# A change to a kernel

A Trainium2 kernel in raw Bass. Each change is traced through the code before it is run; then its result is given, and at the end why.

## The inputs

The reference program's inputs, by name, type and shape:

~~~text
x: float32 [2, 512, 128]
ctx_1024: float32 [2, 154, 128]
mask_BxS2_bk0: bool [2, 154]
mask_BxS_ik0: int32 [2, 512]
L0_xattn_Wq: float32 [32, 128]
L0_xattn_bq: float32 [32]
L0_xattn_Wk: float32 [32, 128]
L0_xattn_bk: float32 [32]
L0_xattn_Wo: float32 [128, 1024]
L0_xattn_bo: float32 [128]
L0_ffn_ln1_w: float32 [128]
L0_ffn_ln1_b: float32 [128]
L0_ffn_ln2_w: float32 [128]
L0_ffn_ln2_b: float32 [128]
L0_ffn_conv_w: float32 [128, 1, 3]
L0_ffn_attn_w: float32 [128, 384]
L0_ffn_proj_w: float32 [128, 128]
L0_ffn_router_w: float32 [128, 4]
L0_ffn_expert_wv: float32 [4, 128, 1024]
L0_ffn_expert_proj: float32 [4, 512, 128]
L1_xattn_Wq: float32 [128, 1024]
L1_xattn_Wkv: float32 [128, 2048]
L1_xattn_Wout: float32 [1024, 128]
L1_xattn_bout: float32 [128]
L1_ffn_Win: float32 [128, 64]
L1_ffn_bin_: float32 [64]
L1_ffn_W1: float32 [64, 16]
L1_ffn_b1: float32 [64, 16]
L1_ffn_W2: float32 [64, 16]
L1_ffn_b2: float32 [64]
L1_ffn_Wout: float32 [64, 128]
L1_ffn_bout: float32 [128]
~~~

## The kernel

This version passes the check below. Parts that the changes do not touch are left out, as marked.

~~~python
from contextlib import ExitStack
import numpy as np
import concourse.bass as bass
from concourse import mybir
F32 = mybir.dt.float32
BF16 = mybir.dt.bfloat16
I32 = mybir.dt.int32
U8 = mybir.dt.uint8
ALU = mybir.AluOpType
ACT = mybir.ActivationFunctionType
AX = mybir.AxisListType
P = 128
B, T, D = 2, 512, 128
QT = T // P
NT = B * QT
KEYS = 154
KM, KR = 128, 26
KPAD = 160
HA, HDA = 8, 4
HB, HDB = 16, 8
HC, HDC = 16, 64
GH = 8
BANK_HEADS = ((0, 3), (3, 6), (6, 8))
UW = GH * KEYS
BLK = GH + GH // 4
E, FF = 4, 512
FC = FF // P
SLOTS = QT + E - 1
NS = B * SLOTS
NEG = -1.0e30
EPS = 1.0e-5
LEAST = -3.0e38
ROW1 = 8
MASK_NEG = 1.0e6
M1 = 64
ROWS = 96
SPLIT = 9 * HDB
SHIFT = SPLIT + 3
HG = 4
(V_LN1W, V_LN1B, V_LN2W, V_LN2B, V_CONV, V_W1, V_B1, V_W2, V_BIN, V_B2, V_BQ, V_BK, V_HM) = (
    0, 1, 2, 3, 4, 7, 15, 23, 31, 32, 33, 34, 35)
V_N = 43
R_BO, R_BOUT1, R_BOUT2, R_RANK, R_N = 0, 1, 2, 3, 4
class Own:
    def __init__(self, eng, sem):
        self.eng, self.sem, self.n = eng, sem, 0
    def __call__(self, ins):
        ins.then_inc(self.sem, 1)
        self.n += 1
    def wait(self):
        self.eng.wait_ge(self.sem, self.n)
class Carve:
    def __init__(self, tensor):
        self.t, self.at = tensor, 0
    def f32(self, cols, rows=P):
        a = self.t[0:rows, self.at:self.at + cols]
        self.at += cols
        return a
    def bf16(self, cols, rows=P):
        return self.f32(cols // 2, rows).bitcast(BF16)
def program(nc, t_in, out):
    ctx = ExitStack()
    with ctx:
        def sb(name, shape, dt=F32):
            return ctx.enter_context(nc.sbuf_tensor(name, shape, dt))
        def sem(name):
            return ctx.enter_context(nc.semaphore(name))
        X = sb("X", [P, NT, D])
        U = sb("U", [P, NT, D])
        XN = sb("XN", [P, NT, D])
        XT = sb("XT", [P, B, T])
        HT = sb("HT", [P, B, T + 2])
# ... lines 73 to 91 left out
        urec = sb("urec", [P, 3, GH])
        mB = sb("mB", [P, B, HB, QT])
        nmf = sb("nmf", [HB * QT, 3, P])
        nm3 = sb("nm3", [HB * QT, B, 3, P], BF16)
        rB = sb("rB", [P, 2, HB])
        lg = sb("lg", [P, 4, NT, E])
        mx = sb("mx", [P, 2, NT])
        chosen = sb("chosen", [P, B, QT + 1, E], BF16)
        beforeb = sb("beforeb", [P, P], BF16)
        fullk = sb("fullk", [P, E, QT])
        slotk = sb("slotk", [P, SLOTS, E - 1])
        lower = sb("lower", [P, 2 * E, E * QT])
        over = sb("over", [P, E, QT])
# ... lines 105 to 108 left out
        pos = sb("pos", [P, B, QT], I32)
        past = sb("past", [P, SLOTS, E - 1])
        slotw = sb("slotw", [P, SLOTS, E - 1])
        slot_ef = sb("slot_ef", [P, 1])
        slot_e = sb("slot_e", [P, B, 1], I32)
        zrow = sb("zrow", [P, D])
        rw = sb("rw", [P, E])
        b2r = sb("b2r", [M1, P])
        wout2 = sb("wout2", [P, D])
        WW = sb("WW", [P, GH, D])
# ... lines 119 to 132 left out
        vT = c.f32(4 * B * KPAD).rearrange("p (r n) -> p r n", r=4)
        assert c.at <= 7632
        c = Carve(cw)
        vaug = c.f32(B * QT * HB * 32).rearrange("p (b t h m) -> p b t h m", b=B, t=QT, h=HB)
        yg = c.f32(4 * T).rearrange("p (g q) -> p g q", g=4)
        yn = c.f32(QT * D).rearrange("p (t d) -> p t d", t=QT)
        yT = c.f32(T).rearrange("p (t q) -> p t q", t=QT)
        BIGW = 22000
        big = sb("big", [P, BIGW])
        c = Carve(big)
        Pt = [c.f32(UW).rearrange("p (h k) -> p h k", h=GH) for _ in range(3)]
        PN = [c.f32(BLK * P) for _ in range(2)]
        PT = [c.f32(BLK * P).rearrange("p (n q) -> p n q", n=BLK) for _ in range(2)]
# ... lines 146 to 148 left out
        vwAr = c.f32(B * 2 * D).rearrange("p (b g o) -> p b g o", b=B, g=2)
        woT = c.f32(HA * D)
        at = c.at
        wk4, wq4 = c.f32(P), c.f32(P)
        zeroA = big[:, at:c.at]
        wqA = c.f32(D, HA * HDA)
        wk4_own, wq4_own = (w.rearrange("p (g r) -> p g r", g=4)[:, :, 0:ROW1] for w in (wk4, wq4))
        own4 = c.f32(2 + HA)
        hm4, e4, s4, b4, r4 = c.f32(2), c.f32(1), c.f32(1), c.f32(1), c.f32(1)
        mask_words = c.f32(B * KEYS // 4).bitcast(I32)
        masku = mask_words.bitcast(U8).rearrange("p (b k) -> p b k", b=B)
        assert c.at <= BIGW, c.at
        c = Carve(big)
        ks, qs = [], []
        for b in range(B):
            ks.append(c.bf16(HB * T, SHIFT).rearrange("p (h t) -> p h t", h=HB))
            qs.append(c.bf16(HB * T, SHIFT).rearrange("p (h t) -> p h t", h=HB))
        at = c.at
        qk = c.f32(2 * T).rearrange("p (s t) -> p s t", s=2)
        tsin = c.f32(2 * T).rearrange("p (s t) -> p s t", s=2)
        P3 = c.bf16(2 * 3 * T).rearrange("p (s a t) -> p s a t", s=2, a=3)
        assert c.at <= BIGW, c.at
        c.at = at
        PTb = c.f32(8 * T).rearrange("p (n q) -> p n q", n=8)
        assert c.at <= BIGW, c.at
        c = Carve(big)
        wv = c.f32(E * 2 * FF).rearrange("p (e n) -> p e n", e=E)
        c.at = HB * T - E * FC * D
        pj = c.f32(E * FC * D).rearrange("p (e f d) -> p e f d", e=E, f=FC)
        c.at = HB * T
        sg = c.f32(2 * FF).rearrange("p (r f) -> p r f", r=2)
        G = c.f32(2 * FF).rearrange("p (r f) -> p r f", r=2)
        WS = c.f32(2 * 2 * FF).rearrange("p (r n) -> p r n", r=2)
        YS = c.f32(B * SLOTS * D).rearrange("p (b s d) -> p b s d", b=B, s=SLOTS)
        assert c.at <= 2 * HB * T
        c.at = 2 * HB * T + 8 * T
        XS = c.f32(SLOTS * D).rearrange("p (s d) -> p s d", s=SLOTS)
        assert c.at <= BIGW, c.at
        XST = [HC2[:].rearrange("p b t -> p (b t)"), HT[:].rearrange("p b t -> p (b t)")]
        c = Carve(big)
        c.at = 3 * UW + 4 * BLK * P
        sT = c.f32(B * T)
        RJ = c.f32(GH * B * T).rearrange("p (j t) -> p j t", j=GH)
        inner = c.f32(2 * B * T).rearrange("p (r t) -> p r t", r=2)
        assert c.at <= BIGW, c.at
        PS = ctx.enter_context(nc.psum_tensor("PS", [P, 8, 512], F32))
        scr_qk = nc.dram_tensor("scr_qk", (B, 2, SPLIT, HB, T), BF16, kind="Internal").ap()
        scr_x = [nc.dram_tensor(f"scr_x{b}", (SLOTS * P, D), F32, kind="Internal").ap() for b in range(B)]
        scr_y = [nc.dram_tensor(f"scr_y{b}", (SLOTS * P, D), F32, kind="Internal").ap() for b in range(B)]
        F_UNIT = (3, 6, 9)
        F_QKV = (14,30)
        F_LN = 26
        F_LATE = 32
        F_VALUES = 42
        F_BETWEEN = 46
        def prec_jobs():
            for c in range(HC // 2 + 1):
                if c < HC // 2:
                    yield "k", c, 2
                    yield "v", c, 1
# ... lines 209 to 219 left out
        PREC = list(prec_jobs())
        def fold_bank(n):
            if n < F_LATE:
                return n % 3
            return 6 + n % 2 if n < F_BETWEEN else 7 - n % 2
        for b in range(B):
            PREC.insert(F_QKV[b], ("xv", b, 1))
        N_PREC = sum(j[2] for j in PREC)
        ld_x = [sem(f"ld_x{b}") for b in range(B)]
        ld_a, ld_wq, ld_wo, ld_mask, ld_vec, ld_cst, ld_rows, ld_c, ld_b, ld_moe, ld_d = (sem(n) for n in (
            "ld_a", "ld_wq", "ld_wo", "ld_mask", "ld_vec", "ld_cst", "ld_rows", "ld_c", "ld_b", "ld_moe", "ld_d"))
        zeroed = sem("zeroed")
        onesb_ready = sem("onesb_ready")
        zeroedC = sem("zeroedC")
        LNS = ("a", "u", "b", "m", "c", "d")
# ... lines 235 to 256 left out
        scr_written = [sem(f"scr_written{b}") for b in range(B)]
        stack_ready = [[sem(f"stack_ready{b}_{g}") for g in range(HB // HG)] for b in range(B)]
        ones_ready = sem("ones_ready")
        s_mm, s_max = sem("s_mm"), sem("s_max")
# ... lines 261 to 264 left out
        st_mm, st_exp, st_masked, av_step, yg_ready = sem("st_mm"), sem("st_exp"), sem("st_masked"), sem("av_step"), sem("yg_ready")
        y_turned, y_norm, yT_mm, yT_ready, proj_mm, attn_added = (sem(n) for n in (
            "y_turned", "y_norm", "yT_mm", "yT_ready", "proj_mm", "attn_added"))
        logit_mm, routed = sem("logit_mm"), sem("routed")
        chosen_ready, rank_mm, placed = sem("chosen_ready"), sem("rank_mm"), sem("placed")
        slots_zeroed = sem("slots_zeroed")
        scattered = [sem(f"scattered{b}") for b in range(B)]
# ... lines 272 to 274 left out
        slot_turned, slot_T = sem("slot_turned"), sem("slot_T")
        hid_mm, val_mm, gate_ready, g_ready, moe_mm, y_ready, moe_added = (sem(n) for n in (
            "hid_mm", "val_mm", "gate_ready", "g_ready", "moe_mm", "y_ready", "moe_added"))
        w_ready = sem("w_ready")
        cb_mm, cb_ready, b2_ready, inner_ready, ww_ready = (sem(n) for n in (
            "cb_mm", "cb_ready", "b2_ready", "inner_ready", "ww_ready"))
# ... lines 281 to 284 left out
        UNITS = {"A": NT, "C": 2 * NT}
        PER = {"A": 1, "C": 2}
        LN_BANK = 7
        R_AT, R_COLS = 64, (QT + 1) * E
        Q4_BANK = (2, 7)
        LN_B_BANK = (3, LN_BANK)
        T_BANK = {"A": 4, "C": 3}
        OUT_BANK = {"A": 7, "C": 6}
        SHIFTS = {"A": 2, "C": 3}
        Z_OWN, Z_CTX, Z_EARLY, Z_WOUT, Z_SLOT, Z_ALL = 1, 2, 5, 6, 8, 15 + SLOTS
        PARTS = ((0, QT), (QT, NT - 1), (NT - 1, NT))
        S_BANK = (7, 1, 0)
        SUM_PARTS = ((0, QT), (QT, NT - 2))
        PIECES = (((0, 2), 2), ((2, 4), 3), ((6, 7), 5), ((7, 8), 6), ((4, 6), 4))
        SUM_PIECES = ((0, 1), (4,))
        DIRECT = {1: 2, 2: 3}
        J_JOIN = GH - 2
        J_FIRST = 2
        J_EARLY1 = 6
        J_EARLY = 4
        J_LATE = 7
        J_DIRECT = 3
        Y_BANK = (4, 5, 6, 4)
        M_TURN = 32 + 1
        M_MERGE = 32 + 6
        S_MAX = (64 - M_MERGE) // 2
        S_TAIL = 17
        S_LN = 21
        S_RANK = 24
        SLOT_PARTS = ((0, QT), (QT, SLOTS))
        N_LNM, N_RANK, N_LNC = 2, 3, SLOTS + 2
        U_LNC, U_LND = 2 * QT - 1, 2 * QT + 6
        PREA = [(kind, b, k) for b in range(B) for kind, k in (("vw", 0), ("vw", 1), ("vr", 0))]
        def max_parts(m):
            if m < M_MERGE:
                return [((0, 1), 2 * (m % 3), s_mm, s_max, m + 1)]
            k = 2 * (m - M_MERGE)
            return [((j,), 5 + (k + j) % 3, s1_mm, s1_max, k + j + 1) for j in range(2)]
        def y_bank(n):
            return 5 - n % 2
        def slot_bank(b, part):
            return 6 if b and part else LN_BANK
        def av_bank(b, g):
            return 4 + g % 2 if b else 4
        ident = cst[:, 0, :]
        identb, mask_qk, mask_kq = cstb[:, 0, :], cstb[:, 1, :], cstb[:, 2, :]
        block = ctx.enter_context(nc.Block())
        @block.sync
        def _(sp):
            i = t_in
            sp.dma_start(ctxT[:, :, 0:KEYS], i["ctxT"]).then_inc(ld_a, 16)
            sp.dma_start(cst[:], i["consts"]).then_inc(ld_cst, 16)
            sp.wait_ge(zeroed, Z_OWN)
            sp.dma_start(wk4_own, i["A_WkT"].rearrange("p (g r) -> p g r", g=4)).then_inc(ld_a, 16)
            sp.dma_start(wqA, i["A_Wq"]).then_inc(ld_wq, 16)
            for g in range(2):
                sp.dma_start(own4[32 * g:32 * g + 32], i["vec"][8 * g:8 * g + 32, V_BQ:V_N]).then_inc(ld_own, 16)
# ... lines 342 to 357 left out
            for b in range(B):
                sp.dma_start(scr_x[b].rearrange("(s p) d -> p s d", p=P),
                             zrow[:].unsqueeze(1).to_broadcast([P, SLOTS, D])).then_inc(slots_zeroed, 16)
            for j in range(2):
                sp.dma_start(win2[:, 64 * j:64 * j + 64], i["D_Win"]).then_inc(ld_d, 16)
# ... lines 363 to 365 left out
            for b in range(B):
                sp.dma_start(ks[b][SPLIT:SHIFT].rearrange("r h t -> r (h t)").rearrange("r (n p) -> r n p", p=P),
                             onesb[0:3].unsqueeze(1).to_broadcast([3, HB * T // P, P])).then_inc(ones_ready, 16)
            for b in range(B):
                for a in range(3):
# ... lines 371 to 375 left out
                sp.wait_ge(scr_written[b], 16 * 6)
                for g in range(HB // HG):
                    hs = slice(HG * g, HG * g + HG)
                    sp.dma_start(ks[b][0:SPLIT, hs, :], scr_qk[b, 1, :, hs, :]).then_inc(stack_ready[b][g], 16)
# ... lines 380 to 386 left out
            sp.wait_ge(st_mm, 32)
            sp.dma_start(wv, i["wv"].rearrange("e p n -> p e n")).then_inc(ld_moe, 16)
            sp.dma_start(pj, i["pj"].rearrange("e (f p) d -> p e f d", p=P)).then_inc(ld_moe, 16)
            for b in range(B):
                sp.wait_ge(scattered[b], 16 * QT)
# ... lines 392 to 394 left out
            for b in range(B):
                sp.wait_ge(y_ready, SLOTS * (b + 1))
                sp.dma_start(scr_y[b].rearrange("(s p) d -> p s d", p=P), YS[:, b]).then_inc(slots_stored[b], 16)
            for k, ((lo, hi), _) in enumerate(PIECES):
# ... lines 399 to 402 left out
        def _(pool):
# ... lines 404 to 410 left out
            def ln_rsqrt(name, seqs=range(B), tiles=None):
                for b in seqs:
                    pool.wait_ge(ln_var[name], b + 1)
                    s = slice(*(tiles or (b * QT, b * QT + QT)))
                    pool.tensor_tensor(rstd[:, s], ve[:, s], minus_half[:, s], ALU.pow).then_inc(ln_rstd[name], 1)
# ... lines 416 to 434 left out
            pool.iota(fullk[:], [[0, E], [P, QT]], base=0, channel_multiplier=0, allow_small_or_imprecise_dtypes=True).then_inc(zeroed, 1)
            pool.iota(slotk[:], [[1, SLOTS], [0, E - 1]], base=0, channel_multiplier=0, allow_small_or_imprecise_dtypes=True).then_inc(zeroed, 1)
            for s in range(SLOTS):
                pool.memset(slotw[:, s, :], float(E ** s)).then_inc(zeroed, 1)
# ... lines 439 to 459 left out
            def scatter(b):
                pool.wait_ge(placed, b + 1)
                pool.wait_ge(slots_zeroed, 16 * B)
                for t in range(QT):
                    pool.indirect_dma_start(scr_x[b], bass.IndirectOffsetOnAxis(ap=pos[:, b, t:t + 1], axis=0),
                                            XN[:, QT * b + t, :], None).then_inc(scattered[b], 16)
            def gather(b, tiles=range(QT)):
                pool.wait_ge(slots_stored[b], 16)
                for t in tiles:
                    pool.indirect_dma_start(XN[:, QT * b + t, :], None, scr_y[b],
                                            bass.IndirectOffsetOnAxis(ap=pos[:, b, t:t + 1], axis=0)).then_inc(gathered[b], 16)
            for n in range(2 * 16):
                s, pair = divmod(n, 2)
# ... lines 473 to 482 left out
            pool.wait_ge(ln_rstd["c"], 1)
            pool.wait_ge(val_mm, NS)
            pool.memset(PN[0][:, GH * P:BLK * P], 0.0).then_inc(zeroedC, 1)
            def second_blocks():
                pool.wait_ge(unit_norm["C"], 2)
                pool.wait_ge(moe_mm, NS)
                pool.memset(PN[1][:, GH * P:BLK * P], 0.0).then_inc(zeroedC, 1)
                pool.wait_ge(zeroedC, 2)
# ... lines 491 to 496 left out
        def _(dve):
            own = Own(dve, own_dve)
            tile = lambda n: slice(n, n + 1)
            def ln_stats(name, src, b, ready, tiles=None):
                ready()
                lo, hi = tiles or (b * QT, b * QT + QT)
                for n in range(lo, hi):
                    own(dve.bn_stats(stats[:, n, :], src[:, n, :]))
                own.wait()
                for n in range(lo, hi):
                    own(dve.bn_aggr(mv[:, n, :], stats[:, n, :]))
                own.wait()
                s = slice(lo, hi)
                dve.tensor_scalar(ve[:, s], mv[:, s, 1], EPS, None, ALU.add).then_inc(ln_var[name], 1)
            def ln_apply(name, src, dst, b, tiles=None):
                dve.wait_ge(ln_rstd[name], b + 1)
                for n in range(*(tiles or (b * QT, b * QT + QT))):
                    dve.tensor_scalar(dst[:, n, :], src[:, n, :], mv[:, n, 0:1], rstd[:, tile(n)],
                                      ALU.subtract, ALU.mult).then_inc(ln_norm[name], 1)
# ... lines 516 to 569 left out
            def add_tile(st, n):
                dve.wait_ge(tile_mm[st], n + 1)
                dve.tensor_tensor(X[:, n, :], PS[:, OUT_BANK[st], 0:D], X[:, n, :], ALU.add).then_inc(tile_added[st], 1)
# ... lines 573 to 589 left out
            def keys_by_head():
                dve.wait_ge(k4_mm, 1)
                dve.wait_ge(ld_mask, 16)
                for j in range(2):
                    own(dve.tensor_scalar(K4[:, :, j, :], PS[:, 0, 0:B * KEYS].rearrange("p (b k) -> p b k", b=B),
                                          own4[:, 1:2], hm4[:, j:j + 1], ALU.add, ALU.mult))
                own.wait()
                for j in range(2):
                    dve.scalar_tensor_tensor(K4[:, :, j, :], masku, r4, K4[:, :, j, :], ALU.mult, ALU.add).then_inc(k4_ready, 1)
            def x_plus(b, row):
                s = slice(QT * b, QT * b + QT)
                own(dve.tensor_tensor(X[:, s, :], X[:, s, :], row.unsqueeze(1).to_broadcast([P, QT, D]), ALU.add))
                own.wait()
            def constants():
                dve.wait_ge(ld_rows, 32)
                for b in range(B):
                    x_plus(b, rowv[:, R_BO, :])
                dve.tensor_scalar(beforeb[:], cst[:, 1, :], 0.0, None, ALU.is_lt).then_inc(consts_ready, 1)
                dve.tensor_copy(cstb[:], cst[:]).then_inc(consts_ready, 1)
                own(dve.tensor_copy(rowbias[:], maskx[:]))
                own.wait()
                own(dve.tensor_scalar(rowbias[:], rowbias[:], -1.0, 1.0, ALU.mult, ALU.add))
                own.wait()
                own(dve.tensor_scalar(rowbias[:], rowbias[:], -MASK_NEG, None, ALU.mult))
# ... lines 614 to 616 left out
            def ln_u_stats(b):
                ln_stats("u", X, b, lambda: dve.wait_ge(tile_added["A"], QT * b + QT))
            def ln_b_stats(b):
                ln_apply("u", X, U, b)
                ln_stats("b", U, b, lambda: dve.wait_ge(ln_norm["u"], QT * b + QT))
            def convolve(b):
                dve.wait_ge(ln_T["b"], b + 1)
                dve.wait_ge(zeroed, Z_ALL)
                h = HT[:, b, :]
                o = HC2[:, b, :]
                own(dve.tensor_scalar(o, h[:, 0:T], vec[:, V_CONV:V_CONV + 1], None, ALU.mult))
                own.wait()
                own(dve.scalar_tensor_tensor(o, h[:, 1:T + 1], vec[:, V_CONV + 1:V_CONV + 2], o, ALU.mult, ALU.add))
                own.wait()
                dve.scalar_tensor_tensor(o, h[:, 2:T + 2], vec[:, V_CONV + 2:V_CONV + 3], o,
                                         ALU.mult, ALU.add).then_inc(conv_ready, 1)
            def rotate(b):
                dve.wait_ge(ld_b, 64)
                for s in range(2):
                    dve.wait_ge(qkv_mm, 4 * b + 2 * s + 2)
                    own(dve.tensor_tensor(qk[:, s], PS[:, 3 + 2 * s, :], cossin[:, 0], ALU.mult))
                    own(dve.tensor_tensor(tsin[:, s], PS[:, 4 + 2 * s, :], cossin[:, 1], ALU.mult))
                own.wait()
                dve.tensor_tensor(qk, qk, tsin, ALU.add).then_inc(qk_ready, 1)
            def split_first():
                dve.wait_ge(qk_ready, 1)
                dve.tensor_copy(P3[:, :, 0, :], qk).then_inc(part_ready[0], 1)
                dve.wait_ge(part_ready[0], 1)
                own(dve.tensor_tensor(qk, qk, P3[:, :, 0, :], ALU.subtract))
                own.wait()
                dve.tensor_copy(P3[:, :, 1, :], qk).then_inc(part_ready[0], 1)
                dve.wait_ge(part_ready[0], 2)
                dve.tensor_tensor(P3[:, :, 2, :], qk, P3[:, :, 1, :], ALU.subtract).then_inc(part_ready[0], 1)
# ... lines 650 to 662 left out
            def split_maxima(b):
                dve.wait_ge(m_turned, b + 1)
                mt = PS[0:HB * QT, 6, 0:P]
                own(dve.tensor_scalar(nmf[:, 0], mt, -1.0, None, ALU.mult))
                own.wait()
                dve.tensor_copy(nm3[:, b, 0], nmf[:, 0]).then_inc(m_part[b], 1)
                dve.wait_ge(m_part[b], 1)
                own(dve.tensor_tensor(nmf[:, 1], nmf[:, 0], nm3[:, b, 0], ALU.subtract))
                own.wait()
                dve.tensor_copy(nm3[:, b, 1], nmf[:, 1]).then_inc(m_part[b], 1)
                dve.wait_ge(m_part[b], 2)
                dve.tensor_tensor(nm3[:, b, 2], nmf[:, 1], nm3[:, b, 1], ALU.subtract).then_inc(m_part[b], 1)
            def maximum(m):
                b, n = divmod(m, 32)
                hp, qt = divmod(n, QT)
                for heads, bank, mm_done, max_done, count in max_parts(m):
                    k = len(heads)
                    h = 2 * hp + heads[0]
                    dve.wait_ge(mm_done, count)
                    dve.tensor_reduce(mB[:, b, h:h + k, qt], PS[:, bank:bank + k, 0:(qt + 1) * P],
                                      AX.X, ALU.max).then_inc(max_done, 1)
            def copy_outputs(b, groups):
                for g in groups:
                    dve.wait_ge(av_step, QT * (4 * b + g + 1))
                    if b:
                        dve.wait_ge(y_turned, QT * b)
                    dve.tensor_copy(yg[:, g, :], PS[:, av_bank(b, g), :]).then_inc(yg_ready, 1)
            def normalise_outputs(b):
                for qt in range(QT):
                    n = QT * b + qt
                    dve.wait_ge(y_turned, n + 1)
                    yv = PS[:, Y_BANK[qt], :].rearrange("p (h m) -> p h m", h=HB)
                    own(dve.reciprocal(rB[:, n % 2, :].unsqueeze(2), yv[:, :, HDB:HDB + 1]))
                    own.wait()
                    if b:
                        dve.wait_ge(yT_mm, b)
                    dve.tensor_tensor(yn[:, qt].rearrange("p (h d) -> p h d", h=HB), yv[:, :, 0:HDB],
                                      rB[:, n % 2, :].unsqueeze(2).to_broadcast([P, HB, HDB]), ALU.mult).then_inc(y_norm, 1)
            def add_attention(b):
                dve.wait_ge(proj_mm, b + 1)
                s = slice(QT * b, QT * b + QT)
                dve.tensor_tensor(U[:, s, :], PS[:, 5, :].rearrange("p (t d) -> p t d", t=QT), U[:, s, :],
                                  ALU.add).then_inc(attn_added, 1)
            def x_plus_u(b):
                s = slice(QT * b, QT * b + QT)
                own(dve.tensor_tensor(X[:, s, :], X[:, s, :], U[:, s, :], ALU.add))
                own.wait()
            def route(b):
                s = slice(QT * b, QT * b + QT)
                dve.wait_ge(logit_mm, b + 1)
                L = PS[:, 6, b * QT * E:(b + 1) * QT * E].rearrange("p (n e) -> p n e", e=E)
# ... lines 714 to 727 left out
            def place_rows(b):
                dve.wait_ge(rank_mm, b + 1)
                R = PS[:, 6, R_AT + b * R_COLS:R_AT + (b + 1) * R_COLS].rearrange("p (t e) -> p t e", e=E)
# ... lines 731 to 748 left out
                own(dve.tensor_copy(slot_e[:, b], slot_ef[:]))
                dve.tensor_copy(pos[:, b], posf[:]).then_inc(placed, 1)
            def fold_last():
                dve.wait_ge(ld_d, 64)
                for j in range(GH):
                    dve.tensor_scalar(WW[:, j, :], wout2[:], vec[:, V_W2 + j:V_W2 + j + 1], None, ALU.mult).then_inc(ww_ready, 1)
                dve.tensor_scalar(b2r[:], ones[0:M1, :], vec[0:M1, V_B2:V_B2 + 1], None, ALU.mult).then_inc(b2_ready, 1)
                dve.wait_ge(cb_mm, 1)
                dve.tensor_tensor(cbias[:], PS[:, LN_BANK, 0:D], rowv[:, R_BOUT2, :], ALU.add).then_inc(cb_ready, 1)
            def ln_m(b):
                ln_stats("m", U, b, lambda: dve.wait_ge(attn_added, b + 1))
                x_plus_u(b)
                dve.wait_ge(v_ready, 3 * B)
                ln_apply("m", U, XN, b)
            def gates(n):
                dve.wait_ge(gate_ready, n + 1)
                dve.wait_ge(val_mm, n + 1)
                if n >= 2:
                    dve.wait_ge(moe_mm, n - 1)
                dve.tensor_tensor(G[:, n % 2], sg[:, n % 2], PS[:, 2 * (n % 2) + 1, :], ALU.mult).then_inc(g_ready, 1)
            def keep_slot(n):
                b, i = divmod(n, SLOTS)
                dve.wait_ge(moe_mm, n + 1)
                dve.tensor_copy(YS[:, b, i], PS[:, y_bank(n), 0:D]).then_inc(y_ready, 1)
            def add_experts(b):
                dve.wait_ge(gathered[b], 16 * QT)
                s = slice(QT * b, QT * b + QT)
                dve.tensor_tensor(X[:, s, :], X[:, s, :], XN[:, s, :], ALU.add).then_inc(moe_added, 1)
# ... lines 777 to 822 left out
            def ln_c_stats():
                add_experts(1)
                ln_stats("c", X, 1, lambda: dve.wait_ge(moe_added, B))
            def ln_c_second():
                ln_apply("c", X, XN, 1)
                dve.wait_ge(ln_norm["c"], NT)
                x_plus(1, rowv[:, R_BOUT1, :])
            def ln_d_first():
                ln_apply("d", X, XN, 0)
                dve.wait_ge(ln_norm["d"], QT)
                dve.wait_ge(cb_ready, 1)
                x_plus(0, cbias[:])
# ... lines 835 to 841 left out
                def part(i):
                    i.then_inc(inner_ready, 1)
# ... lines 844 to 857 left out
            def add_last(pieces):
                for k in pieces:
                    (lo, hi), bank = PIECES[k]
                    dve.wait_ge(ffn_mm, k + 1)
                    dve.tensor_tensor(X[:, lo:hi, :], PS[:, bank, 0:(hi - lo) * D].rearrange("p (t d) -> p t d", d=D),
                                      X[:, lo:hi, :], ALU.add).then_inc(ffn_added, 1)
# ... lines 864 to 878 left out
        def _(act):
            def copy(dst, src, scale=1.0):
                return act.activation(dst, src, ACT.Copy, scale=scale)
            def ln_out(name, dst, w=None, bias=None, seqs=range(B)):
                for b in seqs:
                    act.wait_ge(ln_turned[name], b + 1)
                    bank = LN_B_BANK[b] if name == "b" else LN_BANK
                    if w is None:
                        copy(dst[:, b, :], PS[:, bank, :]).then_inc(ln_T[name], 1)
                    else:
                        act.activation(dst[:, b, :], PS[:, bank, :], ACT.Identity,
                                       scale=w, bias=bias).then_inc(ln_T[name], 1)
# ... lines 891 to 907 left out
            def copy_A(m0, m1):
                for m in range(m0, m1):
                    kind, b, k = PREA[m]
                    bank = 4 + m % 3
                    act.wait_ge(preA_mm, m + 1)
                    if kind == "vw":
                        copy(vwAm[:, b, 512 * k:512 * k + 512], PS[:, bank, :]).then_inc(preA_act, 1)
                    else:
                        copy(vwAr[:, b].rearrange("p g o -> p (g o)"), PS[:, bank, 0:2 * D]).then_inc(preA_act, 1)
            def queries_A(b):
                act.wait_ge(s4_ready, 1)
                act.wait_ge(q4_mm, b + 1)
                act.activation(Q4[:, b, :], PS[:, Q4_BANK[b], :], ACT.Identity, scale=s4, bias=b4).then_inc(q4_ready, 1)
            def copy_C(n0, n1):
                for n in range(n0, n1):
# ... lines 923 to 925 left out
                    if kind == "k":
                        if n == 0:
                            act.wait_ge(zeroed, Z_ALL)
                        for j in range(2):
                            r = slice(64 * j, 64 * j + 64)
                            copy(kz[r, i % 2, j, :], PS[r, bank, 0:B * KEYS], float(HDC) ** -0.5).then_inc(preC_act, 1)
                    elif kind == "v":
                        copy(vT[:, i % 4, :], PS[:, bank, 0:B * KPAD]).then_inc(preC_act, 1)
                    elif kind == "kk":
                        copy(kkC[:, :, i * KEYS:(i + 1) * KEYS],
                             PS[:, bank, 0:B * KEYS].rearrange("p (b k) -> p b k", b=B)).then_inc(preC_act, 1)
                    elif kind == "vw":
                        g, b = i
                        copy(vwCm[:, b, 512 * g:512 * g + 512], PS[:, bank, :]).then_inc(preC_act, 1)
                    elif kind == "vr":
                        g, b = i
                        copy(vwCr[:, b, g, :], PS[:, bank, 0:D]).then_inc(preC_act, 1)
                    else:
                        copy(XN[:, QT * i:QT * i + QT, :].rearrange("p t d -> p (t d)"), PS[:, bank, :]).then_inc(preC_act, 1)
            x_t = t_in["x"].rearrange("b (t p) d -> p b t d", p=P)
            for b in range(B):
# ... lines 947 to 954 left out
            def first_copies():
                queries_A(1)
                copy_A(2, 4)
            units("A", {0: first_copies, 1: lambda: copy_A(4, len(PREA)),
                        NT: lambda: copy_C(0, F_UNIT[0]),
                        NT + 1: lambda: copy_C(F_UNIT[0], F_UNIT[1])})
            ln1 = (vec[:, V_LN1W:V_LN1W + 1], vec[:, V_LN1B:V_LN1B + 1])
            ln_out("b", HT[:, :, 2:T + 2], *ln1, seqs=(0,))
            copy_C(F_UNIT[1], F_LN)
            ln_out("b", HT[:, :, 2:T + 2], *ln1, seqs=(1,))
            copy_C(F_LN, F_VALUES)
            act.wait_ge(preC_act, sum(j[2] for j in PREC[:F_VALUES]))
            for b in range(B):
                v = vaug[:, b].rearrange("p t h m -> p (t h) m")
                copy(v[:, :, 0:HDB], XN[:, QT * b:QT * b + QT, :].rearrange("p t (h d) -> p (t h) d", h=HB)).then_inc(v_ready, 1)
                copy(v[:, :, HDB:HDB + 1], ones[:, 0:QT * HB].unsqueeze(2)).then_inc(v_ready, 1)
                copy_C(F_VALUES + 2 * b, F_VALUES + 2 * b + 1)
                copy(v[:, :, HDB + 1:32], ones[:, 0:32 - HDB - 1].unsqueeze(1).to_broadcast([P, QT * HB, 32 - HDB - 1]),
                     0.0).then_inc(v_ready, 1)
                copy_C(F_VALUES + 2 * b + 1, F_VALUES + 2 * b + 2)
            copy_C(F_VALUES + 2 * B, len(PREC))
            act.wait_ge(scr_written[B - 1], 16 * 6)
            def turn_outputs(b):
                act.wait_ge(yT_mm, b + 1)
                copy(yT[:].rearrange("p t q -> p (t q)"), PS[:, LN_BANK, :]).then_inc(yT_ready, 1)
            ln2 = (vec[:, V_LN2W:V_LN2W + 1], vec[:, V_LN2B:V_LN2B + 1])
            def slots_out(b, part):
                lo, hi = SLOT_PARTS[part]
                act.wait_ge(slot_turned, len(SLOT_PARTS) * b + part + 1)
                act.activation(XST[b][:, lo * P:hi * P], PS[:, slot_bank(b, part), 0:(hi - lo) * P], ACT.Identity,
                               scale=ln2[0], bias=ln2[1]).then_inc(slot_T, 1)
            for n in range(B * 4 * QT * 2):
                s, pair = divmod(n, 2)
                w = T - P * (s % QT)
                act.wait_ge(st_mm, n + 1)
                if s >= 2:
                    act.wait_ge(av_step, s - 1)
                slot = 4 * (s % 2) + 2 * pair
                act.activation(PTb[:, slot:slot + 2, 0:w], PS[:, 2 * pair:2 * pair + 2, 0:w], ACT.Exp,
                               scale=float(HDB) ** -0.5).then_inc(st_exp, 1)
                if n == 2 * S_TAIL + 1:
                    turn_outputs(0)
                if n == 2 * S_LN + 1:
                    ln_out("m", XT, *ln2, seqs=(0,))
            wv_flat = wv.rearrange("p e n -> p (e n)")
            expert_of = []
            def load_experts(b):
                act.wait_ge(placed, b + 1)
                packed = act.value_load(slot_e[0:1, b, 0:1], min_val=0, max_val=E ** SLOTS - 1)
                for t in range(SLOTS):
                    expert_of.append(act.snap((packed >> (2 * t)) & (E - 1)))
            def copy_weights(n):
                if n >= 2:
                    act.wait_ge(val_mm, n - 1)
                for half in range(2):
                    copy(WS[:, n % 2, half * FF:half * FF + FF],
                         wv_flat[:, bass.ds(expert_of[n] * (2 * FF) + half * FF, FF)]).then_inc(w_ready, 1)
            load_experts(0)
            act.wait_ge(ld_moe, 32)
            copy_weights(0)
            for part in range(len(SLOT_PARTS)):
                slots_out(0, part)
            copy_weights(1)
            turn_outputs(1)
            for n in range(NS):
                act.wait_ge(hid_mm, n + 1)
                if n >= 2:
                    act.wait_ge(g_ready, n - 1)
                act.activation(sg[:, n % 2], PS[:, 2 * (n % 2), :], ACT.Silu).then_inc(gate_ready, 1)
                if n + 2 < SLOTS or SLOTS <= n < NS - 2:
                    copy_weights(n + 2)
                if n == N_LNM:
                    ln_out("m", XT, *ln2, seqs=(1,))
                if n == SLOTS - 1:
                    load_experts(1)
                    copy_weights(n + 1)
                    for part in range(len(SLOT_PARTS)):
                        slots_out(1, part)
                    copy_weights(n + 2)
                elif n == N_LNC + 2:
                    ln_out("c", XT, seqs=(0,))
            def ln_d_out(b):
                lo, hi = PARTS[b]
                act.wait_ge(ln_turned["d"], b + 1)
                copy(XT[:].rearrange("p b t -> p (b t)")[:, lo * P:hi * P], PS[:, LN_BANK, 0:(hi - lo) * P]).then_inc(ln_T["d"], 1)
            def inner_input(b):
                lo, hi = PARTS[b]
                act.wait_ge(s_in_mm, b + 1)
                act.activation(sT[:, lo * P:hi * P], PS[:, S_BANK[b], 0:(hi - lo) * P], ACT.Identity,
                               bias=vec[:, V_BIN:V_BIN + 1]).then_inc(s_in_ready, 1)
                act.wait_ge(s_in_ready, b + 1)
            def inner_units(b, js):
                c = slice(PARTS[b][0] * P, PARTS[b][1] * P)
                for j in js:
                    act.activation(RJ[:, j, c], sT[:, c], ACT.Relu, scale=vec[:, V_W1 + j:V_W1 + j + 1],
                                   bias=vec[:, V_B1 + j:V_B1 + j + 1]).then_inc(relu_ready, 1)
            def first_inner():
                inner_input(0)
                inner_units(0, range(J_FIRST))
# ... lines 1054 to 1066 left out
        def _(pe):
            def mm(o, lhsT, rhs, start=True, stop=True):
                return pe.matmul(o, lhsT, rhs, start=start, stop=stop)
            def hold_clock(bank, n):
                for _ in range(n):
                    mm(PS[:, bank, :].rearrange("p (a n) -> p a n", a=4), onesb[:],
                       onesb[:].unsqueeze(1).to_broadcast([P, 4, P]))
            def turn(name, src, seqs=range(B)):
                for b in seqs:
                    bank = LN_B_BANK[b] if name == "b" else LN_BANK
                    pe.wait_ge(ln_norm[name], QT * b + QT)
                    if b:
                        pe.wait_ge(ln_T[name], b)
                    for t in range(QT):
                        i = pe.transpose(PS[:, bank, t * P:t * P + P], src[:, QT * b + t, :], ident)
                    i.then_inc(ln_turned[name], 1)
            def weigh_values(st, v, vwm, vwr):
# ... lines 1084 to 1086 left out
                pe.wait_ge(unit_PT[st], v + 1)
                if hg == 0 and n >= 1:
                    pe.wait_ge(tile_added[st], n)
                elif st == "A":
                    pe.wait_ge(q4_ready, B)
                for k in range(BLK):
# ... lines 1093 to 1097 left out
                    i = mm(PS[:, OUT_BANK[st], 0:D], PT[v % 2][:, k, :], w,
                           start=hg == 0 and k == 0, stop=hg == per - 1 and k == BLK - 1)
                if hg == per - 1:
                    i.then_inc(tile_mm[st], 1)
# ... lines 1102 to 1133 left out
            def units_C(kk, vwm, vwr, between, scored):
                n_u, per = UNITS["C"], PER["C"]
                for u in range(n_u + 3):
                    if u < n_u:
# ... lines 1138 to 1141 left out
                        for k, (h0, h1) in enumerate(BANK_HEADS):
# ... lines 1143 to 1147 left out
                            elif k == 2:
                                pe.wait_ge(gate_ready, NS)
                            mm(o, XT[:, b, t * P:t * P + P], kk[:, b, at:at + w]).then_inc(scores_mm["C"], 1)
                    if u in scored:
                        scored[u]()
# ... lines 1153 to 1179 left out
            def queries_A(b):
                pe.wait_ge(wq_ready, 1)
                pe.wait_ge(ln_T["a"], b + 1)
                mm(PS[:, Q4_BANK[b], :], wq4, XT[:, b, :]).then_inc(q4_mm, 1)
# ... lines 1184 to 1241 left out
            def first_gap():
                fold_A(0, 2)
                turn("a", XN, (1,))
            def folds_A():
                queries_A(1)
                fold_A(2, len(PREA))
            def second_gap():
                fold_C(F_UNIT[0], F_UNIT[1])
                turn("b", XN, (0,))
# ... lines 1251 to 1253 left out
            def queries_keys(b):
                pe.wait_ge(conv_ready, b + 1)
                if b:
                    pe.wait_ge(qk_ready, b)
                else:
                    pe.wait_ge(tile_added["A"], NT)
                for s in range(4):
                    mm(PS[:, 3 + s, :], aqkv[:, s, :], HC2[:, b, :]).then_inc(qkv_mm, 1)
# ... lines 1262 to 1271 left out
            def turn_maxima(b):
                pe.wait_ge(*((s1_max, 2 * (64 - M_MERGE)) if b else (s_max, 32)))
                if b:
                    pe.wait_ge(m_part[0], 1)
                pe.transpose(PS[0:HB * QT, 6, 0:P], mB[:, b].rearrange("p h t -> p (h t)"), ident).then_inc(m_turned, 1)
            def scores_for_maximum(m):
                b, n = divmod(m, 32)
# ... lines 1279 to 1333 left out
            def turn_outputs(b, tiles):
                for qt in tiles:
                    if qt == 0:
                        pe.wait_ge(yg_ready, 4 * b + 4)
                        pe.wait_ge(m_part[B - 1], 1)
                        if b:
                            pe.wait_ge(routed, b)
                    if qt == QT - 1:
                        pe.wait_ge(y_norm, QT * b + 1)
                    for g in range(4):
                        i = pe.transpose(PS[:, Y_BANK[qt], g * P:g * P + P], yg[:, g, qt * P:qt * P + P], ident)
                    i.then_inc(y_turned, 1)
            def turn_normalised(b):
                pe.wait_ge(y_norm, QT * b + QT)
                if b:
                    pe.wait_ge(cb_ready, 1)
                    pe.wait_ge(slot_T, len(SLOT_PARTS))
                for qt in range(QT):
                    i = pe.transpose(PS[:, LN_BANK, qt * P:qt * P + P], yn[:, qt], ident)
                i.then_inc(yT_mm, 1)
            def project_outputs(b):
                pe.wait_ge(yT_ready, b + 1)
                for qt in range(QT):
                    i = mm(PS[:, 5, qt * P:qt * P + P], yT[:, qt], projw[:])
                i.then_inc(proj_mm, 1)
            def logits(b):
                pe.wait_ge(ln_T["m"], b + 1)
                for t in range(QT):
                    n = QT * b + t
                    i = mm(PS[:, 6, n * E:n * E + E], XT[:, b, t * P:t * P + P], rw[:])
                i.then_inc(logit_mm, 1)
            def rank_rows(b):
                pe.wait_ge(chosen_ready, b + 1)
                R = PS[:, 6, R_AT + b * R_COLS:R_AT + (b + 1) * R_COLS].rearrange("p (t e) -> p t e", e=E)
                mm(R, beforeb[:], chosen[:, b], stop=False)
                for t in range(QT):
                    i = mm(R[:, t + 1:, :], onesb[:], chosen[:, b, t:t + 1, :].to_broadcast([P, QT - t, E]),
                           start=False, stop=t == QT - 1)
                i.then_inc(rank_mm, 1)
            def turn_slots(b, part):
                lo, hi = SLOT_PARTS[part]
                if part == 0:
                    pe.wait_ge(slots_loaded[b], 16)
                    pe.wait_ge(cb_ready, 1)
                    pe.wait_ge(ln_T["m"], b + 1)
                elif b == 0:
                    pe.wait_ge(slot_T, part)
                for t in range(lo, hi):
                    i = pe.transpose(PS[:, slot_bank(b, part), (t - lo) * P:(t - lo) * P + P], XS[:, t, :], ident)
                i.then_inc(slot_turned, 1)
            slot_of = []
            def load_slots(b):
                pe.wait_ge(placed, b + 1)
                packed = pe.value_load(slot_e[0:1, b, 0:1], min_val=0, max_val=E ** SLOTS - 1)
                for t in range(SLOTS):
                    slot_of.append(pe.snap((packed >> (2 * t)) & (E - 1)))
            for s in range(2 * 16):
                b, step = divmod(s, 16)
# ... lines 1392 to 1397 left out
                w = T - kt * P
                for pair in range(2):
                    if s >= 1:
                        pe.wait_ge(st_exp, 2 * (s - 1) + pair + 1)
                    else:
                        pe.wait_ge(s_max, M_MERGE - 1 + pair)
                    for j in range(2):
                        h = 4 * g + 2 * pair + j
                        o = PS[:, 2 * pair + j, 0:w]
                        i = mm(o, ks[b][:, h, kt * P:kt * P + P], qs[b][:, h, kt * P:T], stop=b == 0)
                        if b:
                            i = mm(o[:, 0:P], identb, mask_kq, start=False)
                    i.then_inc(st_mm, 1)
                    if s < S_MAX:
                        scores_for_maximum(M_MERGE + 2 * s + pair)
                if s >= 1 and s != 16:
                    outputs(s - 1)
                if s == S_MAX:
# ... lines 1416 to 1419 left out
                elif s == S_TAIL + 1:
                    project_outputs(0)
                elif s == S_LN:
                    turn("m", XN, (0,))
# ... lines 1424 to 1435 left out
            pj_flat = pj.rearrange("p e f d -> p (e f d)")
            def hidden(n, half, bank):
                b, i = divmod(n, SLOTS)
                x = XST[b][:, i * P:i * P + P]
                for f in range(FC):
                    w = WS[:, n % 2, half * FF + f * P:half * FF + f * P + P]
                    q = mm(PS[:, bank, f * P:f * P + P], w, x)
                return q
            def gate_half(n):
                b, i = divmod(n, SLOTS)
                for part, (lo, _) in enumerate(SLOT_PARTS):
                    if i == lo:
                        pe.wait_ge(slot_T, len(SLOT_PARTS) * b + part + 1)
                if n >= 2:
                    pe.wait_ge(g_ready, n - 1)
                pe.wait_ge(w_ready, 2 * n + 1)
                hidden(n, 0, 2 * (n % 2)).then_inc(hid_mm, 1)
            def value_half(n):
                pe.wait_ge(w_ready, 2 * n + 2)
                hidden(n, 1, 2 * (n % 2) + 1).then_inc(val_mm, 1)
            def project(n):
                if n == 0:
                    pe.wait_ge(ld_moe, 32)
                pe.wait_ge(g_ready, n + 1)
                if n >= 2:
                    pe.wait_ge(y_ready, n - 1)
                elif n == 0:
                    pe.wait_ge(attn_added, B)
                for f in range(FC):
                    i = mm(PS[:, y_bank(n), 0:D], G[:, n % 2, f * P:f * P + P],
                           pj_flat[:, bass.ds(slot_of[n] * (FC * D) + f * D, D)], start=f == 0, stop=f == FC - 1)
                i.then_inc(moe_mm, 1)
            for n in range(NS):
                if n == 0:
                    turn_normalised(1)
                gate_half(n)
                if n == 0:
                    project_outputs(1)
                elif n == N_RANK:
                    logits(1)
                value_half(n)
                if n == N_LNM:
                    turn("m", XN, (1,))
                if n >= 1 and n != SLOTS:
                    project(n - 1)
                if n == N_RANK:
                    rank_rows(1)
                elif n == SLOTS - 1:
                    project(n)
                    load_slots(1)
                    for part in range(len(SLOT_PARTS)):
                        turn_slots(1, part)
                elif n == N_LNC + 2:
                    turn("c", XN, (0,))
            pe.wait_ge(g_ready, NS - 1)
            def turn_d(b):
                lo, hi = PARTS[b]
                pe.wait_ge(ln_norm["d"], hi)
                if b:
                    pe.wait_ge(ln_T["d"], b)
                    pe.wait_ge(s_in_ready, 1)
                for t in range(hi - lo):
                    i = pe.transpose(PS[:, LN_BANK, t * P:t * P + P], XN[:, lo + t, :], ident)
                i.then_inc(ln_turned["d"], 1)
            def inner_input(b):
                lo, hi = PARTS[b]
                pe.wait_ge(ln_T["d"], b + 1)
                if b == 1:
                    pe.wait_ge(unit_shift["C"], 6 * NT)
                mm(PS[:, S_BANK[b], 0:(hi - lo) * P], win2[:],
                   XT[:].rearrange("p b t -> p (b t)")[:, lo * P:hi * P]).then_inc(s_in_mm, 1)
            def last_outputs(b):
                pe.wait_ge(inner_ready, (GH + 1) * (b + 1))
                for k in SUM_PIECES[b]:
                    (lo, hi), bank = PIECES[k]
                    for t in range(lo, hi):
                        i = mm(PS[:, bank, (t - lo) * P:(t - lo) * P + P], inner[:, 0, t * P:t * P + P], wout2[:])
                    i.then_inc(ffn_mm, 1)
# ... lines 1514 to 1518 left out
            def direct_outputs(b, js):
                (lo, hi), bank = PIECES[DIRECT[b]]
                for j in js:
                    pe.wait_ge(relu_ready, GH * b + j + 1)
                    i = mm(PS[:, bank, 0:D], RJ[:, j, lo * P:hi * P], WW[:, j, :], start=j == 0, stop=j == GH - 1)
                if j == GH - 1:
                    i.then_inc(ffn_mm, 1)
# ... lines 1526 to 1533 left out
def _rope():
    f32 = np.float32
    inv = (f32(1.0) / f32(10000.0) ** (np.arange(0, HDB, 2, dtype=f32) / f32(HDB))).astype(f32)
    fr = np.arange(T, dtype=f32)[:, None] * inv[None, :]
    emb = np.concatenate([fr, fr], axis=1)
    sign = np.where(np.arange(HDB) < HDB // 2, -1.0, 1.0).astype(f32)
    cos, sin = np.cos(emb), np.sin(emb) * sign
    return np.ascontiguousarray(np.stack([np.repeat(cos.T, HB, 0), np.repeat(sin.T, HB, 0)], 1), f32)
def _consts():
    i = np.arange(P)
    later = i[None, :] > i[:, None]
    return np.ascontiguousarray(np.stack([np.eye(P), np.where(later, NEG, 0.0), np.where(later.T, NEG, 0.0)], 1), np.float32)
def _layout(a):
# ... lines 1547 to 1550 left out
    vec[:, V_CONV:V_CONV + 3] = a["L0_ffn_conv_w"][:, 0, :]
    for half in range(2):
        r, j = slice(M1 * half, M1 * half + M1), slice(GH * half, GH * half + GH)
        vec[r, V_W1:V_W1 + GH] = a["L1_ffn_W1"][:, j]
        vec[r, V_B1:V_B1 + GH] = a["L1_ffn_b1"][:, j]
# ... lines 1556 to 1562 left out
    rows[R_RANK, 0:NT * E] = np.tile(np.arange(E, 0, -1), NT)
    w = a["L0_ffn_attn_w"]
    by_dim = np.arange(HB * HDB).reshape(HB, HDB).T
    turned = np.roll(by_dim, -(HDB // 2), axis=0)
    q, k, v = w[:, 0:D], w[:, D:2 * D], w[:, 2 * D:3 * D]
# ... lines 1568 to 1579 left out
def kernel(**inputs):
    import concourse.bacc as bacc
    from concourse.bass_utils import run_bass_kernel_spmd
    arrays = {f"in_{k}": np.ascontiguousarray(v) for k, v in _layout({k: np.asarray(v) for k, v in inputs.items()}).items()}
    nc = bacc.Bacc("TRN2", target_bir_lowering=False, num_devices=1)
    t_in = {k[3:]: nc.dram_tensor(k, a.shape, mybir.dt.from_np(a.dtype), kind="ExternalInput").ap()
            for k, a in arrays.items()}
    out = nc.dram_tensor("out", (B, T, D), F32, kind="ExternalOutput").ap()
    program(nc, t_in, out)
    r = run_bass_kernel_spmd(nc, [arrays], core_ids=[0])
    return r.results[0]["out"]
~~~

## The check

Each version is built for the chip and then run in the instruction-level simulator with its race detector on. The run must end, and the outputs must be finite and agree with the reference within bounds. A version can fail by a data race, a semaphore race, a deadlock, NaN or inf, wrong values, a read of memory that it has not written, or a refusal by the build. The simulator fills memory that was never written with NaN and refuses most reads of bytes that still belong to an earlier tile.

## Change 1, to the kernel above

~~~diff
--- before.py
+++ after.py
@@ -311,6 +311,7 @@
         S_TAIL = 17
         S_LN = 21
         S_RANK = 24
+        S_COPY = 27
         SLOT_PARTS = ((0, QT), (QT, SLOTS))
         N_LNM, N_RANK, N_LNC = 2, 3, SLOTS + 2
         U_LNC, U_LND = 2 * QT - 1, 2 * QT + 6
@@ -983,6 +984,19 @@
                 act.wait_ge(slot_turned, len(SLOT_PARTS) * b + part + 1)
                 act.activation(XST[b][:, lo * P:hi * P], PS[:, slot_bank(b, part), 0:(hi - lo) * P], ACT.Identity,
                                scale=ln2[0], bias=ln2[1]).then_inc(slot_T, 1)
+            wv_flat = wv.rearrange("p e n -> p (e n)")
+            expert_of = []
+            def load_experts(b):
+                act.wait_ge(placed, b + 1)
+                packed = act.value_load(slot_e[0:1, b, 0:1], min_val=0, max_val=E ** SLOTS - 1)
+                for t in range(SLOTS):
+                    expert_of.append(act.snap((packed >> (2 * t)) & (E - 1)))
+            def copy_weights(n, halves=range(2)):
+                if n >= 2:
+                    act.wait_ge(val_mm, n - 1)
+                for half in halves:
+                    copy(WS[:, n % 2, half * FF:half * FF + FF],
+                         wv_flat[:, bass.ds(expert_of[n] * (2 * FF) + half * FF, FF)]).then_inc(w_ready, 1)
             for n in range(B * 4 * QT * 2):
                 s, pair = divmod(n, 2)
                 w = T - P * (s % QT)
@@ -996,25 +1010,13 @@
                     turn_outputs(0)
                 if n == 2 * S_LN + 1:
                     ln_out("m", XT, *ln2, seqs=(0,))
-            wv_flat = wv.rearrange("p e n -> p (e n)")
-            expert_of = []
-            def load_experts(b):
-                act.wait_ge(placed, b + 1)
-                packed = act.value_load(slot_e[0:1, b, 0:1], min_val=0, max_val=E ** SLOTS - 1)
-                for t in range(SLOTS):
-                    expert_of.append(act.snap((packed >> (2 * t)) & (E - 1)))
-            def copy_weights(n):
-                if n >= 2:
-                    act.wait_ge(val_mm, n - 1)
-                for half in range(2):
-                    copy(WS[:, n % 2, half * FF:half * FF + FF],
-                         wv_flat[:, bass.ds(expert_of[n] * (2 * FF) + half * FF, FF)]).then_inc(w_ready, 1)
-            load_experts(0)
-            act.wait_ge(ld_moe, 32)
-            copy_weights(0)
+                if n == 2 * S_COPY:
+                    load_experts(0)
+                    act.wait_ge(ld_moe, 32)
+                if pair and S_COPY <= s < S_COPY + 4:
+                    copy_weights((s - S_COPY) // 2, ((s - S_COPY) % 2,))
             for part in range(len(SLOT_PARTS)):
                 slots_out(0, part)
-            copy_weights(1)
             turn_outputs(1)
             for n in range(NS):
                 act.wait_ge(hid_mm, n + 1)
@@ -1466,14 +1468,14 @@
                            pj_flat[:, bass.ds(slot_of[n] * (FC * D) + f * D, D)], start=f == 0, stop=f == FC - 1)
                 i.then_inc(moe_mm, 1)
             for n in range(NS):
+                gate_half(n)
                 if n == 0:
                     turn_normalised(1)
-                gate_half(n)
-                if n == 0:
-                    project_outputs(1)
                 elif n == N_RANK:
                     logits(1)
                 value_half(n)
+                if n == 0:
+                    project_outputs(1)
                 if n == N_LNM:
                     turn("m", XN, (1,))
                 if n >= 1 and n != SLOTS:
~~~

### Trace

1. The diff, in order.
   - Constants: adds `S_COPY = 27`.
   - ScalarE: `wv_flat`, `load_experts` and `copy_weights` move above the exponential loop, and `copy_weights` gains `halves`. They touch `WS`, `wv`, `slot_e`, `placed`, `val_mm` and `w_ready`.
   - ScalarE loop: at n = 54 it calls `load_experts(0)` and waits `ld_moe` 32. At each odd n of s = 27..30 it makes one half copy into `WS`.
   - ScalarE after the loop: the old `load_experts(0)`, `ld_moe` wait, `copy_weights(0)` and `copy_weights(1)` go.
   - TensorE: `gate_half(0)` now precedes `turn_normalised(1)`, and `project_outputs(1)` follows `value_half(0)`. Banks 0, 1, 5 and 7 are touched.

2. The trips of the new copies. The call is `copy_weights((s - S_COPY) // 2, ((s - S_COPY) % 2,))`.
   - s = 27, n = 55: slot 0, half 0.
   - s = 28, n = 57: slot 0, half 1.
   - s = 29, n = 59: slot 1, half 0.
   - s = 30, n = 61: slot 1, half 1.
   `w_ready` reaches 4 in the order 0/0, 0/1, 1/0, 1/1. The waits `2 * n + 1` and `2 * n + 2` ask for 1, 2, 3, 4, so the counts agree. `val_mm` is waited only for n >= 2, so none of these four copies waits on it.

3. Are the sources of the copies ready? `wv` covers words 0..4095 of `big`. The sync queue loads it after `sp.wait_ge(st_mm, 32)`, when all 16 steps of sequence 0 have issued and completed their score products. That region was `ks[0]`, used by b = 0. The queue loads `wv` and `pj` for 32 in all, and `ld_moe` 32 is the full count of both, so it means landed data. `slot_e[0:1, 0]` is guarded by `placed` 1. In `place_rows` the copy to `slot_e` comes before the copy to `pos` that raises `placed`. Lines between may matter only to values. The source side closes.

4. Can the wait on `placed` at n = 54 stop the machine? TensorE has by then issued step 27 at most. `rank_rows(0)` belongs near `S_RANK = 24`, but its call and the vector engine's sequence of `place_rows(0)` against `copy_outputs(1, g)` are in left-out lines. If `place_rows(0)` stood behind the last `copy_outputs`, it would wait for `av_step` 32 and a cycle would exist. The printed lines do not show that. This stays open with no finding.

5. Where does `WS` lie? The third carve of `big` sets `c.at = HB * T` = 8192. `sg` takes 2 * 512 = 1024, to 9216. `G` takes 1024, to 10240. `WS` takes 2 * 2 * 512 = 2048, to 12288. So `WS[:, 0]` is words 10240..11263 and `WS[:, 1]` is 11264..12287, on all 128 partitions.

6. What else lies there? The attention carve gives each `c.bf16(HB * T, SHIFT)` 8192 / 2 = 4096 words. `ks[0]` is 0..4095, `qs[0]` 4096..8191, `ks[1]` 8192..12287 and `qs[1]` 12288..16383. Within `ks[1]`, head h starts at 8192 + 256h. Heads 8..11 fill 10240..11263, which is `WS[:, 0]`. Heads 12..15 fill 11264..12287, which is `WS[:, 1]`. The rows 0..74 are shared.

7. When is each head last read? TensorE runs `mm(o, ks[b][:, h, kt * P:kt * P + P], ...)` with `h = 4 * g + 2 * pair + j`. The line that sets g and kt is left out. Printed lines fix both: the exponential width `T - P * (s % QT)` gives kt = s % 4, and `copy_outputs` waits `av_step` at `QT * (4 * b + g + 1)` for group g, so groups come in rising order, four steps each. Hence s = 24..27 read heads 8..11 and s = 28..31 read heads 12..15.

8. Are the slot 0 copies safe? The copy at n = 55 writes words 10240..10751, heads 8 and 9. ScalarE has passed `act.wait_ge(st_mm, 56)`, which is pair 1 of s = 27. Matmuls complete in program order by the Trainium skill's TensorE page, so all reads of heads 8..11 have finished. The copy at n = 57 writes heads 10 and 11, also finished. Slot 0 closes. The additional readers `scores_for_maximum` run only for s < `S_MAX` = (64 - 38) // 2 = 13, long before.

9. Are the slot 1 copies safe? At n = 59 ScalarE has waited `st_mm` 60, that is, s = 29 pair 1, then writes 11264..11775: heads 12 and 13. Remaining readers are s = 30 pair 0 (heads 12, 13, kt = 2, columns 256..383) and s = 31 pair 0 (kt = 3, columns 384..511).
   - s = 30 pair 0 waits `st_exp` 2 * 29 + 0 + 1 = 59, met by the exponential n = 58. The copy comes after the exponential n = 59. Nothing makes the copy wait for `st_mm` 61, and nothing makes this matmul wait for the copy. The two are unordered, a write against a read of the same bytes.
   - s = 31 pair 0 waits `st_exp` 61, met by the exponential n = 60, which is queued behind the copy on a strict FIFO. That read therefore finds float32 weights in place of keys of heads 12 and 13.

10. The fourth copy, n = 61, writes 11776..12287: heads 14 and 15. ScalarE has waited `st_mm` 62. The reader s = 31 pair 1 waits `st_exp` 2 * 30 + 1 + 1 = 62, met by the exponential n = 61, which stands just before the copy. Again no wait joins the copy and the matmul. Before the change these copies stood after the loop, behind `st_mm` 64. That wait went with the removed block, and no new one replaces it for slot 1.

11. The TensorE reorder. `gate_half(0)` writes bank 0 after `slot_T` 1. That ScalarE instruction is behind the last exponentials, so reads of banks 0..3 are behind it. `gate_half(1)` writes bank 2 after the same point. `turn_normalised(1)` still waits `slot_T` 2 before bank 7. ScalarE's `turn_outputs(1)` needs `yT_mm` 2, which TensorE reaches after `gate_half(0)`, whose waits are `slot_T` 1 and `w_ready` 1, both raised earlier. No cycle appears. `project_outputs(1)` writes bank 5 before `project(0)`, which waits `attn_added` B. The `elif n == N_RANK` branch still runs `logits(1)` between the halves of slot 2. This part closes.

12. Weighing. The unordered write of `WS[:, 1]` over `ks[1]` heads 12..15 holds on every schedule, because no semaphore joins the copies at n = 59 and n = 61 to the matmuls of s = 30 and s = 31. Wrong scores follow from the same overlap, but the race is met first, at s = 30. The open point about `placed` is only possible. The forecast is a data race in SBUF.

Verdict before the run: it fails with a data race (chance of passing: 4 in 100).

### Result

The version failed with a data race.

~~~text
RaceCondition: Single-core race (core 0)
READ(big) without proper synchronization with prior op WRITE(big) which is Activation instruction #218, but this READ is only synchronized with Activation instructions through #216.
Prior Instruction I-2029 : ACT Activation out=[dt.float32@big_set+11264:[[22000, 128], [1, 512]]] in=[dt.float32@big_set:R[Activation_tmp_2027][[22000, 128], [1, 512]], 0, 1, 0] func=ActivationFunctionType.Copy  update:S[w_ready]++1
Current Instruction I-3882 :  PE Matmult wait:S[st_exp]>=59 out=[dt.float32@PS_set:[[4096, 128], [1, 256]]] in=[dt.bfloat16@big_set+30976:[[44000, 75], [1, 256]], dt.bfloat16@big_set+22784:[[44000, 75], [1, 128]]] start_tensor_calc=True stop_tensor_calc=False tile_size=(128, 128) tile_position=(0, 0) 
~~~

## Trying a fix

Steps 9 and 10 found it: I-2029 is the n = 59 copy to word 11264, and I-3882 is the s = 30 matmul waiting `st_exp` 59. Slot 1 must wait for `st_mm` 64, so its copies return behind the loop; slot 0 stays early.

~~~diff
--- before.py
+++ after.py
@@ -1014,8 +1014,9 @@
                     load_experts(0)
                     act.wait_ge(ld_moe, 32)
-                if pair and S_COPY <= s < S_COPY + 4:
-                    copy_weights((s - S_COPY) // 2, ((s - S_COPY) % 2,))
+                if pair and S_COPY <= s < S_COPY + 2:
+                    copy_weights(0, (s - S_COPY,))
             for part in range(len(SLOT_PARTS)):
                 slots_out(0, part)
+            copy_weights(1)
             turn_outputs(1)
             for n in range(NS):
~~~

The slot 1 copies now stand behind the loop's wait for `st_mm` 64, which covers every read of heads 12 to 15. `w_ready` still rises in slot order to 4. The failing run reached the old n = 59 copy, so the waits for `placed` and `ld_moe` had been met. The remaining risk is the reordered TensorE tail, never reached by that run, with left-out vector lines. Its printed waits form no cycle, so a pass is likely. Chance of passing: 88 in 100.

The patched version passed the check.

The pass, not run on a chip, confirms order on the reused words, and that the `placed` wait and TensorE reorder end in the simulator. The patch cures the fault but gives up the early slot 1 copies. "Slot 1 must wait for `st_mm` 64" is too strong for half 0: heads 12 and 13 are last read at `st_mm` 63. Carving `WS` into words no longer in use is another place to mend.

## Why change 1 failed

The deciding rule comes from the code and the message: when two engines access shared bytes and one access is a write, the later access needs a wait that covers the earlier access. Before the change, the slot 1 copies stood behind the whole exponential loop, whose last `st_mm` wait counts the last score matmul.

A chip would be harmed (not run): the s = 31, pair 0 matmul is queued after the copy through ScalarE's strict FIFO (the Trainium skill's TensorE page), and reads weights as keys.

The trace in hindsight. Step 9, resting on the layout in steps 5 to 7, decided it. Step 7 inferred g and kt around a left-out line. Step 4, "issued step 27 at most", is false: s = 28, pair 0 waits `st_exp` 55, which n = 54 meets. Step 10, "That wait went with the removed block", is false: `act.wait_ge(st_mm, n + 1)` stays in the loop, and the copies moved ahead of its last trips. Step 12, "no semaphore joins the copies", is false for s = 31, pair 0: `st_exp` 61 orders it behind the n = 59 copy. Step 11, "between the halves of slot 2", is false: `N_RANK` is 3, so `logits(1)` runs between the halves of slot 3; this does not change the result. The doubt about `placed` is settled for the simulator: the patched version keeps that wait at n = 54 and ends.

To carry over. When copies move earlier into a loop and their buffer shares words with that loop's operands, compute which operand slice each copy covers and check that the waits before it, directly or through another engine, cover that slice's last reader.
